# A change to a kernel

A Trainium2 kernel in raw Bass. Each change is traced through the code before it is run; then its result is given, and at the end why.

## The inputs

From the reference program:

~~~python
kernel_name = 'mk_seq_preln_d2_jaxref_r8_b128a2'
~~~

The reference program's inputs, by name, type and shape:

~~~text
L0_attn_x: float32 [4, 1024, 128]
L0_attn_Wqkv: float32 [384, 128]
L0_attn_bqkv: float32 [384]
L0_attn_Wo: float32 [128, 128]
L0_attn_bo: float32 [128]
L0_attn_wq: float32 [8]
L0_attn_wk: float32 [8]
L0_ffn_Wqkv: float32 [6, 128, 3072]
L0_ffn_q_scale: float32 [6, 64]
L0_ffn_k_scale: float32 [6, 64]
L0_ffn_Wo: float32 [6, 1024, 128]
L0_ffn_ln_g: float32 [6, 128]
L0_ffn_ln_b: float32 [6, 128]
L0_ffn_W1: float32 [6, 128, 682]
L0_ffn_b1: float32 [6, 682]
L0_ffn_W2: float32 [6, 341, 128]
L0_ffn_b2: float32 [6, 128]
L1_attn_Wc_down: float32 [128, 64]
L1_attn_Wq_up: float32 [64, 128]
L1_attn_Wkv_up: float32 [64, 16]
L1_attn_Wc_proj: float32 [128, 128]
L1_ffn_w_gate: float32 [352, 128]
L1_ffn_w_up: float32 [352, 128]
L1_ffn_w_down: float32 [128, 352]
~~~

## The kernel

This version passes the check below. Parts that the changes do not touch are left out, as marked.

~~~python
import numpy as np
import concourse.bass as bass
from concourse import mybir
from contextlib import ExitStack
F32 = mybir.dt.float32
BF16 = mybir.dt.bfloat16
ALU = mybir.AluOpType
ACT = mybir.ActivationFunctionType
AX = mybir.AxisListType
ds = bass.ds
P = 128
BATCH, SEQ = 4, 1024
TOK = BATCH * SEQ
CH = 512
NCH = TOK // CH
HEADS, HD = 16, 8
GRP = 4
NGRP = HEADS // GRP
QT = SEQ // P
PARTS = 3
STACK = PARTS * PARTS * HD
KROWS = 96
NEG = -1.0e30
LN_EPS, RMS_EPS = 1e-5, 1e-6
def alloc(ctx, nc, tag):
    taken = []
    def sb(name, shape, dt=F32):
        return ctx.enter_context(nc.sbuf_tensor(f"{tag}_{name}", shape, dt))
    def ps(name, shape, dt=F32):
        return ctx.enter_context(nc.psum_tensor(f"{tag}_{name}", shape, dt))
    def sem(name):
        taken.append(nc.alloc_semaphore(f"{tag}_{name}"))
        return taken[-1]
# ... lines 34 to 37 left out
    def sem2(name):
        return [sem(f"{name}{u}") for u in range(2)]
    return sb, ps, sem, sem2
# ... lines 41 to 44 left out
def load_residual(nc, x_t, XR):
    with ExitStack() as ctx:
        sb, ps, sem, sem2 = alloc(ctx, nc, "in")
        x_loaded = sem("x_loaded")
# ... lines 49 to 54 left out
def store_residual(nc, out_t, XR):
    with ExitStack() as ctx:
        sb, ps, sem, sem2 = alloc(ctx, nc, "out")
        out_stored = sem("out_stored")
# ... lines 59 to 64 left out
def project_heads(nc, tag, XR, ident, ones, ones_mean, w, q_parts, k_parts, v_rows):
    rms = "wq" in w
    KF = P if rms else HD
    LAT = 64
    with ExitStack() as ctx:
        sb, ps, sem, sem2 = alloc(ctx, nc, tag)
# ... lines 71 to 80 left out
        hml = sb("hml", [P, 2, PARTS, 2, CH], BF16)
# ... lines 82 to 94 left out
        else:
            w_down = sb("w_down", [P, LAT])
            w_q = sb("w_q", [LAT, P])
            w_kv = sb("w_kv", [LAT, 2 * HD])
# ... lines 99 to 103 left out
        w_loaded, mhalf_set = sem("w_loaded"), sem("mhalf_set")
# ... lines 105 to 118 left out
        def _(sp):
            if rms:
                sp.dma_start(w_sb[:, :], w["Wqkv_t"]).then_inc(w_loaded, 16)
                sp.dma_start(bias[:, 0:1], w["bqkv"][0:P, :]).then_inc(w_loaded, 16)
                sp.dma_start(bias[:, 1:2], w["bqkv"][P:2 * P, :]).then_inc(w_loaded, 16)
                sp.dma_start(vbias[:, :], w["bv_row"].to_broadcast([P, P])).then_inc(w_loaded, 16)
                sp.dma_start(head_mean[:, :], w["head_mean"]).then_inc(w_loaded, 16)
                sp.dma_start(gain[:, 0:1], w["wq"]).then_inc(w_loaded, 16)
                sp.dma_start(gain[:, 1:2], w["wk"]).then_inc(w_loaded, 16)
            else:
                sp.dma_start(w_down[:, :], w["w_down"]).then_inc(w_loaded, 16)
                sp.dma_start(w_q[:, :], w["w_q"]).then_inc(w_loaded, 16)
                sp.dma_start(w_kv[:, :], w["w_kv"]).then_inc(w_loaded, 16)
            with sp.Fori(0, NCH // 2) as cc:
                for u in range(2):
                    cols = ds((2 * cc + u) * CH, CH)
                    sp.wait_ge(vn_ready[u], cc + 1)
                    sp.dma_start(v_rows[cols, :].rearrange("(t p) f -> p t f", p=P), vn[:, u]).then_inc(v_stored[u], 16)
                for u in range(2):
                    cols = ds((2 * cc + u) * CH, CH)
                    stores = [(dst[:, :, cols].rearrange("a f n -> f a n"), hml[0:rows, u, :, s, :])
                              for (s, rows), dst in zip(sides, (q_parts, k_parts))]
# ... lines 141 to 148 left out
        def _(pe):
            pe.wait_ge(w_loaded, 16 * n_w)
            with pe.Fori(0, NCH // 2) as cc:
# ... lines 152 to 174 left out
                for u in range(2):
# ... lines 176 to 181 left out
                    else:
                        pe.wait_ge(lat_ready[u], cc + 1)
                        pe.matmul(pQ[u][:, :], w_q[:, :], lat[:, u], start=True, stop=True)
                        pe.matmul(pK[u][0:HD, :], w_kv[:, 0:HD], lat[:, u], start=True, stop=True)
                        for t in range(CH // P):
                            mm = pe.matmul(pV[u][:, t * HD:(t + 1) * HD], lat[:, u, t * P:(t + 1) * P],
                                           w_kv[:, HD:2 * HD], start=True, stop=True)
# ... lines 189 to 199 left out
        def _(dve):
            dve.wait_ge(w_loaded, 16 * n_w)
            with dve.Fori(0, NCH // 2) as cc:
# ... lines 203 to 225 left out
                if rms:
# ... lines 227 to 229 left out
                    for u in range(2):
# ... lines 231 to 233 left out
                        dve.tensor_copy(rinv_wide[:, u].rearrange("p s t (h d) -> p (s t h) d", d=HD),
                                        bcast_last(rinv[:, u], HD)).then_inc(wide_ready[u], 1)
# ... lines 236 to 241 left out
                for u in range(2):
                    dve.wait_ge(hi_ready[u], cc + 1)
                    for s, rows in sides:
                        mm = dve.tensor_tensor(rest[0:rows, u, s], qkn[0:rows, u, s], hml[0:rows, u, 0, s], ALU.subtract)
                    mm.then_inc(rest_ready[u], 1)
                for u in range(2):
                    dve.wait_ge(mid_ready[u], cc + 1)
                    for s, rows in sides:
                        mm = dve.tensor_tensor(hml[0:rows, u, 2, s], rest[0:rows, u, s], hml[0:rows, u, 1, s], ALU.subtract)
                    mm.then_inc(lo_ready[u], 1)
        @block.scalar
        def _(act):
            act.wait_ge(w_loaded, 16 * n_w)
            with act.Fori(0, NCH // 2) as cc:
# ... lines 256 to 262 left out
                for u in range(2):
# ... lines 264 to 271 left out
                    else:
                        act.activation(qkn[:, u, 0], pQ[u][:, :], ACT.Copy, scale=float(HD) ** -0.5)
                        act.activation(qkn[0:HD, u, 1], pK[u][0:HD, :], ACT.Copy).then_inc(qkn_ready[u], 1)
                for u in range(2):
                    act.wait_ge(parts_stored[u], 16 * 2 * cc)
                    act.wait_ge(qkn_ready[u], cc + 1)
                    for s, rows in sides:
                        mm = act.activation(hml[0:rows, u, 0, s], qkn[0:rows, u, s], ACT.Copy)
                    mm.then_inc(hi_ready[u], 1)
                for u in range(2):
                    act.wait_ge(rest_ready[u], cc + 1)
                    for s, rows in sides:
                        mm = act.activation(hml[0:rows, u, 1, s], rest[0:rows, u, s], ACT.Copy)
                    mm.then_inc(mid_ready[u], 1)
        @block.gpsimd
        def _(pool):
            pool.memset(mhalf[:, :], -0.5).then_inc(mhalf_set, 1)
            pool.wait_ge(mhalf_set, 1)
            with pool.Fori(0, NCH // 2) as cc:
# ... lines 291 to 293 left out
def attend(nc, tag, XR, ident, w, q_parts, k_parts, v_rows, causal, many_keys):
    KH = GRP if many_keys else 1
# ... lines 296 to 298 left out
    max_units = []
    for j in range(GRP):
        for qt in range(QT):
            for kh in range(NQH):
                width = min(CH, (qt + 1) * P - kh * CH) if causal else CH
                if width > 0:
                    max_units.append((j, qt, kh, width))
    NU, NM = len(units), len(max_units)
    STEPS = BATCH * NGRP
    with ExitStack() as ctx:
        sb, ps, sem, sem2 = alloc(ctx, nc, tag)
        QS = sb("QS", [KROWS, NGRP, GRP, SEQ], BF16)
        KS = sb("KS", [KROWS, NGRP, KH, SEQ], BF16)
        VS = sb("VS", [P, NGRP, QT, KH, 32])
        ones_row = sb("ones_row", [PARTS, KH, SEQ], BF16)
        zero_row = sb("zero_row", [PARTS, GRP, SEQ], BF16)
        PT = sb("PT", [P, 4, 2, CH])
        row_max = sb("row_max", [P, GRP * QT, NQH])
        neg_max = sb("neg_max", [P, GRP * QT])
        shift = sb("shift", [GRP * QT, P])
        shift_rest = sb("shift_rest", [GRP * QT, P])
        shift_parts = sb("shift_parts", [GRP * QT, PARTS, P], BF16)
        z_sb = sb("z_sb", [P, 2, NQH, CH])
        NDEN = GRP * SEQ // P
        den = sb("den", [P, NDEN])
        den_inv = sb("den_inv", [P, NDEN])
        inv_rows = sb("inv_rows", [P, NQH, CH])
        ZN = sb("ZN", [P, NGRP, SEQ])
        spread_den = sb("spread_den", [P, P])
        wo = sb("wo", [P, NGRP, P])
        bo = sb("bo", [P, 1])
        if causal:
            mask_f = sb("mask_f", [P, 2, P])
            mask = sb("mask", [P, 2, P], BF16)
            ident_b = sb("ident_b", [P, P], BF16)
        pS = [ps(f"pS{v}", [P, 2, CH]) for v in range(2)]
# ... lines 335 to 341 stand in the diff
        shift_t, shift_copied, shift_hi, shift_r, shift_mid, shift_done = (
            sem(n) for n in ("shift_t", "shift_c", "shift_hi", "shift_r", "shift_mid", "shift_done"))
        scores, exps, pv_done = sem("scores"), sem("exps"), sem("pv_done")
        z_copied, den_placed, inv_ready, inv_placed, inv_spread, zn_ready = (
            sem(n) for n in ("z_copied", "den_placed", "inv_ready", "inv_placed", "inv_spread", "zn_ready"))
        wo_ps, wo_added, rows_set = sem("wo_ps"), sem("wo_added"), sem("rows_set")
        block = ctx.enter_context(nc.Block())
        LAST = BATCH - 1
        def batches(eng, body):
            body(0, True, False)
            with eng.Fori(1, LAST) as b:
                body(b, False, False)
            body(LAST, False, True)
        @block.sync
        def _(sp):
            sp.dma_start(wo[:, :, :], w["wo_pad"]).then_inc(w_loaded, 16)
            sp.dma_start(spread_den[:, :], w["spread_den"]).then_inc(w_loaded, 16)
            if causal:
# ... lines 360 to 380 stand in the diff
                                 ).then_inc(v_loaded[v], 16)
            def place_shift(g, n):
                v = g
                sp.wait_ge(shift_done, n + 1)
# ... lines 385 to 393 stand in the diff
                    r = 32 * j + HD
                    sp.dma_start(den[32 * j:32 * j + 32, :], z_sb[r:r + 1, g % 2].rearrange("o h (p n) -> o (h p) n", n=NDEN)
                                 ).then_inc(den_placed, 16)
                sp.wait_ge(inv_ready, n + 1)
                for j in range(GRP):
                    r = 32 * j + HD
                    sp.dma_start(inv_rows[r:r + 1].rearrange("o h (p n) -> o (h p) n", n=NDEN), den_inv[32 * j:32 * j + 32, :]
                                 ).then_inc(inv_placed, 16)
            def body(b, first, last):
                for g in range(NGRP):
                    n = b * NGRP + g
                    if g > 0 or not first:
                        invert((g - 1) % NGRP, n - 1)
                        if g == 0 or not last:
                            sp.wait_ge(pv_done, n * NU)
                            load(b + 1 if g > 0 else b, (g - 1) % NGRP)
                    if not (last and g == NGRP - 1):
                        place_shift((g + 1) % NGRP, n + 1)
                if last:
                    invert(NGRP - 1, b * NGRP + NGRP - 1)
            batches(sp, body)
        def spread(pe, b, n, qh):
            pe.wait_ge(inv_placed, 16 * GRP * (n + 1))
            pe.wait_ge(zn_ready, n * NQH + qh)
            pe.wait_ge(wo_added, NQH * b)
            pe.matmul(pX[:, :], spread_den[:, :], inv_rows[:, qh], start=True, stop=True).then_inc(inv_spread, 1)
        AT_INVERT, AT_HALF = NM // 5, [NM // 2, 5 * NM // 8]
        AT_WO = [3 * NM // 4, 7 * NM // 8]
        def project(pe, b, c):
            pe.wait_ge(zn_ready, NQH * NGRP * (b + 1))
            pe.wait_ge(wo_added, NQH * b + c)
            for g in range(NGRP):
                mm = pe.matmul(pX[:, :], wo[:, g], ZN[:, g, c * CH:(c + 1) * CH], start=(g == 0), stop=(g == NGRP - 1))
            mm.then_inc(wo_ps, 1)
# ... lines 428 to 435 stand in the diff
                    spread(pe, before[0], before[2], AT_HALF.index(i))
                if before and before[1] == NGRP - 1 and i in AT_WO:
                    project(pe, before[0], AT_WO.index(i))
                pe.wait_ge(max_read, n * NM + max(i - 1, 0))
                diag = causal and (qt + 1) * P - kh * CH <= CH
                mm = pe.matmul(pM[m][:, 0:width], QS[:, v, j, qt * P:(qt + 1) * P],
                               KS[:, v, j if many_keys else 0, kh * CH:kh * CH + width], start=True, stop=not diag)
                if diag:
                    mm = pe.matmul(pM[m][:, width - P:width], ident_b[:, :], mask[:, 1], start=False, stop=True)
                mm.then_inc(max_scores, 1)
                yield 1
            pe.wait_ge(neg_ready, n + 1)
            pe.transpose(pM[0][0:GRP * QT, 0:P], neg_max[:, :], ident[:, :]).then_inc(shift_t, 1)
            yield 1
# ... lines 450 to 456 stand in the diff
                pass
            def step(b, g, n, ahead, before):
                v = g
                pe.wait_ge(shift_placed[v], 48 * (b + 1))
                pe.wait_ge(v_loaded[v], 16 * KH * (b + 1))
                maxima = max_pass(pe, *ahead, before) if ahead else iter(())
                per = -(-NM // NU) + 1
                def some_maxima(k):
                    for _ in range(k):
                        next(maxima, None)
                def pv(i):
                    qh, kt = units[i]
                    c0 = first_col[qh, kt]
                    if kt == 0:
                        pe.wait_ge(z_copied, n * NQH + qh)
                    last_kt = i + 1 == NU or units[i + 1][0] != qh
                    pe.wait_ge(exps, 2 * (n * NU + i) + 2)
                    for j in range(GRP):
                        slot = (2 * i + j // 2) % 4
                        mm = pe.matmul(pZ[32 * j:32 * j + 32, c0:CH], VS[:, v, kt, j if many_keys else 0, :],
                                       PT[:, slot, j % 2, c0:CH], start=(kt == 0), stop=last_kt)
                    mm.then_inc(pv_done, 1)
                for i, (qh, kt) in enumerate(units):
                    c0 = first_col[qh, kt]
                    q0 = qh * CH + c0
                    diag = causal and kt * P >= qh * CH
                    for h in range(2):
                        pe.wait_ge(exps, 2 * n * NU + max(2 * i + h - 1, 0))
                        for k in range(2):
                            j = 2 * h + k
                            mm = pe.matmul(pS[h][:, k, c0:CH], KS[:, v, j if many_keys else 0, kt * P:(kt + 1) * P],
                                           QS[:, v, j, q0:(qh + 1) * CH], start=True, stop=not diag)
                            if diag:
                                mm = pe.matmul(pS[h][:, k, c0:c0 + P], ident_b[:, :], mask[:, 0], start=False, stop=True)
                        mm.then_inc(scores, 1)
                        some_maxima(per // 4)
# ... lines 493 to 498 left out
                    some_maxima(per // 4)
                for _ in maxima:
                    pass
                pv(NU - 1)
            def body(b, first, last):
                for g in range(NGRP):
                    n = b * NGRP + g
                    ahead = None if last and g == NGRP - 1 else (b + (g + 1) // NGRP, (g + 1) % NGRP, n + 1)
                    before = None if first and g == 0 else (b if g > 0 else b - 1, (g - 1) % NGRP, n - 1)
                    step(b, g, n, ahead, before)
                if last:
                    for qh in range(NQH):
                        spread(pe, b, n, qh)
                    for c in range(NQH):
                        project(pe, b, c)
            batches(pe, body)
        @block.scalar
        def _(act):
            def body(b, first, last):
                for g in range(NGRP):
                    n = b * NGRP + g
                    def copy_z(qh):
                        act.wait_ge(pv_done, n * NU + max(i for i, u in enumerate(units) if u[0] == qh) + 1)
                        act.activation(z_sb[:, g % 2, qh], pZ[:, :], ACT.Copy).then_inc(z_copied, 1)
                    if not (first and g == 0):
                        act.wait_ge(zn_ready, (n - 1) * NQH)
                    for i, (qh, kt) in enumerate(units):
                        c0 = first_col[qh, kt]
                        for h in range(2):
                            act.wait_ge(pv_done, n * NU + max(i - 1, 0))
                            act.wait_ge(scores, 2 * (n * NU + i) + h + 1)
                            act.activation(PT[:, (2 * i + h) % 4, :, c0:CH], pS[h][:, :, c0:CH], ACT.Exp).then_inc(exps, 1)
                        if qh > 0 and kt == 0:
                            copy_z(qh - 1)
                    copy_z(NQH - 1)
            act.wait_ge(w_loaded, 48)
# ... lines 535 to 551 stand in the diff
                dve.tensor_copy(ident_b[:, :], ident[:, :]).then_inc(masks_set, 1)
            def invert(n):
                dve.wait_ge(den_placed, 16 * GRP * (n + 1))
                dve.reciprocal(den_inv[:, :], den[:, :]).then_inc(inv_ready, 1)
            def normalise(b, g, n, halves=range(NQH)):
                for qh in halves:
                    dve.wait_ge(wo_ps, NQH * b)
                    dve.wait_ge(inv_spread, n * NQH + qh + 1)
                    dve.tensor_tensor(ZN[:, g, qh * CH:(qh + 1) * CH], z_sb[:, g % 2, qh], pX[:, :], ALU.mult).then_inc(zn_ready, 1)
            def add_projection(b, c):
                cols = ds(b * SEQ + c * CH, CH)
                dve.wait_ge(wo_ps, NQH * b + c + 1)
                if causal:
                    dve.tensor_tensor(XR[:, cols], XR[:, cols], pX[:, :], ALU.add).then_inc(wo_added, 1)
                else:
                    dve.scalar_tensor_tensor(out=XR[:, cols], in0=pX[:, :], scalar=bo[:, :], in1=XR[:, cols],
                                             op0=ALU.add, op1=ALU.add).then_inc(wo_added, 1)
            def maxima(g, n, before, middle=None):
                for i, (j, qt, kh, width) in enumerate(max_units):
                    if middle and i == AT_INVERT:
                        invert(middle[2])
                    if middle and i in AT_HALF:
                        normalise(*middle, [AT_HALF.index(i)])
                    if middle and middle[1] == NGRP - 1 and i in AT_WO:
                        add_projection(middle[0], AT_WO.index(i))
                    dve.wait_ge(max_scores, n * NM + i + 1)
                    dve.tensor_reduce(row_max[:, j * QT + qt, kh:kh + 1], pM[i % 2][:, 0:width], AX.X, ALU.max).then_inc(max_read, 1)
                dve.wait_ge(max_read, (n + 1) * NM)
                dve.wait_ge(shift_t, n)
                dve.tensor_reduce(neg_max[:, :], row_max[:, :, :], AX.X, ALU.max, negate=True).then_inc(neg_ready, 1)
                dve.wait_ge(shift_t, n + 1)
                dve.tensor_copy(shift[:, :], pM[0][0:GRP * QT, 0:P]).then_inc(shift_copied, 1)
                dve.wait_ge(shift_copied, n + 1)
                if before:
                    dve.wait_ge(shift_placed[before[0]], 48 * before[1])
                dve.tensor_copy(shift_parts[:, 0], shift[:, :]).then_inc(shift_hi, 1)
# ... lines 588 to 597 left out
            def body(b, first, last):
                for g in range(NGRP):
                    n = b * NGRP + g
                    before = None if first and g == 0 else (b if g > 0 else b - 1, (g - 1) % NGRP, n - 1)
                    if not (last and g == NGRP - 1):
                        maxima((g + 1) % NGRP, n + 1, (g, b + 1), before)
                    else:
                        invert(n - 1)
                        normalise(*before)
                if last:
                    invert(n)
                    normalise(b, NGRP - 1, n)
                    for c in range(NQH):
                        add_projection(b, c)
            batches(dve, body)
def layer_norm_all(nc, tag, src, dst, ident, ones, ones_mean):
    with ExitStack() as ctx:
        sb, ps, sem, sem2 = alloc(ctx, nc, tag)
# ... lines 616 to 622 left out
        mhalf_set = sem("mhalf_set")
# ... lines 624 to 627 left out
        def _(pe):
            with pe.Fori(0, NCH // 2) as cc:
# ... lines 630 to 642 left out
        def _(dve):
            with dve.Fori(0, NCH // 2) as cc:
# ... lines 645 to 660 left out
        def _(act):
            with act.Fori(0, NCH // 2) as cc:
# ... lines 663 to 666 left out
        def _(pool):
            pool.memset(mhalf[:, :], -0.5).then_inc(mhalf_set, 1)
            pool.wait_ge(mhalf_set, 1)
            with pool.Fori(0, NCH // 2) as cc:
# ... lines 671 to 676 left out
WIN = 32
# ... lines 678 to 686 left out
def local_transformer(nc, d, XR, ident, ones, ones_mean):
    with ExitStack() as outer:
        X = outer.enter_context(nc.sbuf_tensor("lt_X", [P, TOK], F32))
        layer_norm_all(nc, "lt_ln", XR, X, ident, ones, ones_mean)
        v_dram = nc.dram_tensor("lt_v", (WIN + TOK, INNER), F32, kind="Internal").ap()
        local_layers(nc, d, X, ident, ones, ones_mean, v_dram)
        with ExitStack() as ctx:
            sb, ps, sem, sem2 = alloc(ctx, nc, "lt_res")
            summed = sem("summed")
# ... lines 696 to 700 left out
def local_layers(nc, d, X, ident, ones, ones_mean, v_dram):
    with ExitStack() as ctx:
        sb, ps, sem, sem2 = alloc(ctx, nc, "lt")
# ... lines 704 to 750 left out
        consts_loaded, zeros_set, consts_made, zero_stored = (sem(n) for n in ("consts_l", "zeros", "consts_m", "zero_st"))
        qkv_loaded, wo_loaded, ff_loaded, gain_loaded, tab_made = (sem(n) for n in ("qkv_l", "wo_l", "ff_l", "gain_l", "tab_m"))
        first_zero, xs_ready, tile_copied = sem("first_zero"), sem("xs_ready"), sem("tile_copied")
        proj, raw_done, proj_read = sem("proj"), sem("raw_done"), sem("proj_read")
        ss_done, guarded, rn_ready, qn_ready, rot_c_ready, rot_s_ready, rot_ready = (
            sem(n) for n in ("ss_done", "guarded", "rn_r", "qn_r", "rot_c_r", "rot_s_r", "rot_r"))
        qk_t, qk_evac, prev_copied = sem("qk_t"), sem("qk_evac"), sem("prev_copied")
        sc_ready, mx_ready, sub_ready, ex_ready, dn_ready, dinv_ready = (
            sem(n) for n in ("sc_r", "mx_r", "sub_r", "ex_r", "dn_r", "dinv_r"))
        ex_tr, ex_evac, pv_ready, zn_ready = sem("ex_tr"), sem("ex_evac"), sem("pv_r"), sem("zn_r")
        z_tr, z_evac, wo_ready, x_added = sem("z_tr"), sem("z_evac"), sem("wo_r"), sem("x_added")
        v_stored, v_loaded = sem("v_stored"), sem("v_loaded")
# ... lines 763 to 767 left out
        def tiles(eng, l, body):
            def step(s, inside=False):
                body(s, l * NT + s, lambda lag: inside or lag <= s < NT + lag)
            for s in range(FILL + 1):
                step(s)
            with eng.Fori(FILL + 1, NT) as s:
# ... lines 774 to 777 left out
        def _(sp):
# ... lines 779 to 784 left out
            with sp.Fori(0, DEPTH) as l:
# ... lines 786 to 795 left out
                def body(s, n, on):
                    if on(1):
                        m = n - 1
                        halves = [(v_blk[c * 64:c * 64 + 64, w, :, c * 64:c * 64 + 64],
                                   v_dram[ds((s - 1) * P + w * WIN, 2 * WIN), :].rearrange("k (h c d) -> k h c d", c=2, d=LD)[:, :, c, :])
                                  for c in range(2) for w in range(NW)]
                        sp.compute_val(16 * (m + 1))
                        sp.compute_val(m)
                        sp.wait_ge(v_stored, 16 * (m + 1))
                        sp.wait_ge(pv_ready, m)
                        for dst, src in halves:
                            sp.dma_start(dst, src).then_inc(v_loaded, 16)
                    if on(0):
                        rows = v_dram[ds(WIN + s * P, P), :]
                        loaded = 16 * 2 * NW * (n - 1 if on(1) else n)
                        sp.compute_val(loaded)
                        sp.wait_ge(proj_read, 6 * (n + 1))
                        sp.wait_ge(v_loaded, loaded)
                        sp.dma_start(rows, v_sb[:, :]).then_inc(v_stored, 16)
                tiles(sp, l, body)
        @block.tensor
        def _(pe):
            pe.wait_ge(consts_made, 2)
            pe.wait_ge(first_zero, 1)
            with pe.Fori(0, DEPTH) as l:
# ... lines 821 to 823 left out
                def body(s, n, on):
# ... lines 825 to 898 left out
                tiles(pe, l, body)
# ... lines 900 to 933 left out
                with pe.Fori(0, PAIRS - 1) as cc:
# ... lines 935 to 937 left out
        def _(act):
            act.wait_ge(first_zero, 1)
            act.wait_ge(zeros_set, 3)
            with act.Fori(0, DEPTH) as l:
                act.wait_ge(xs_ready, BATCH * (2 * l + 1))
                act.activation(xs_tile[:, :], XS[:, 0:P], ACT.Copy).then_inc(tile_copied, 1)
                def body(s, n, on):
# ... lines 945 to 999 left out
                tiles(act, l, body)
# ... lines 1001 to 1023 left out
                with act.Fori(0, PAIRS - 1) as cc:
# ... lines 1025 to 1027 left out
        def _(pool):
# ... lines 1029 to 1035 left out
            with pool.Fori(0, DEPTH) as l:
# ... lines 1037 to 1041 left out
                def body(s, n, on):
                    if not on(0):
                        return
                    for side in range(2):
                        pool.wait_ge(guarded, 2 * n + side + 1)
                        pool.tensor_tensor(rn[:, side], ssg[:, side], mhalf[:, :].to_broadcast([P, LH]), ALU.pow).then_inc(rn_ready, 1)
                        pool.wait_ge(qn_ready, 2 * n + side + 1)
                        t = s % QT
                        tb = tab_g[:, 0, ds(t, 1), side, :].rearrange("p o n -> p (o n)")
                        pool.tensor_tensor(rot_c[:, side], qn[:, side], bcast_mid(tb, LH), ALU.mult).then_inc(rot_c_ready, 1)
                pool.wait_ge(tab_made, l + 1)
                tiles(pool, l, body)
                with pool.Fori(0, NCH // 2) as cc:
# ... lines 1055 to 1059 left out
        def _(dve):
# ... lines 1061 to 1067 left out
            with dve.Fori(0, DEPTH) as l:
# ... lines 1069 to 1072 left out
                def body(s, n, on):
# ... lines 1074 to 1104 left out
                    if on(3):
                        m = n - 3
                        dve.wait_ge(wo_ready, m + 1)
                        cols = ds((s - 3) * P, P)
                        dve.tensor_tensor(X[:, cols], X[:, cols], pZ[:, 0:P], ALU.add).then_inc(x_added, 1)
# ... lines 1110 to 1143 left out
                tiles(dve, l, body)
                dve.wait_ge(x_added, NT * (l + 1))
                shift()
                def norm(cc, k):
                    for u in range(2):
                        cols = ds((2 * cc + u) * CH, CH)
                        dve.wait_ge(f_mean[u], k + 1)
                        dve.tensor_tensor(cen[:, u], XS[:, cols], pP[u][:, :], ALU.subtract).then_inc(f_cen[u], 1)
# ... lines 1152 to 1167 left out
                def mlp(cc, k, ahead):
# ... lines 1169 to 1176 left out
                    for u in range(2):
                        cols = ds((2 * cc + u) * CH, CH)
                        dve.wait_ge(f_out[u], k + 1)
                        dve.scalar_tensor_tensor(out=X[:, cols], in0=pZ[:, u * CH:(u + 1) * CH], scalar=small[:, 6:7],
                                                 in1=X[:, cols], op0=ALU.add, op1=ALU.add).then_inc(f_added[u], 1)
# ... lines 1182 to 1184 left out
                with dve.Fori(0, PAIRS - 1) as cc:
# ... lines 1186 to 1257 left out
def fp4_vector(dve, q, k, lanes, wait_src, src, dst, wait_dst=None):
# ... lines 1259 to 1276 left out
    for bounds, last in ((BOUNDS_2, False), (BOUNDS_1, True)):
# ... lines 1278 to 1283 left out
        if not last:
# ... lines 1285 to 1300 left out
def fp4_gpsimd(pool, q, k, lanes):
    for u in lanes:
        pool.wait_ge(q.half_r[u], k + 1)
        pool.wait_ge(q.mag_r[u], k + 1)
        pool.tensor_tensor(blocks(q.unit[:, u]), blocks(q.sign[:, u]), bcast_last(q.half_scale[:, u], QB),
                           ALU.mult).then_inc(q.unit_r[u], 1)
# ... lines 1307 to 1316 left out
def quantise_weights(nc, d, ident, w_gate, w_up, w_down):
    with ExitStack() as ctx:
        sb, ps, sem, sem2 = alloc(ctx, nc, "fw")
# ... lines 1320 to 1323 left out
        loaded, transposed, evacuated = sem("loaded"), sem("transposed"), sem("evacuated")
# ... lines 1325 to 1352 left out
        def _(pool):
            fp4_gpsimd(pool, q, 0, (0, 1))
            fp4_gpsimd(pool, q, 1, (0,))
def quantise_tokens(nc, XN, ident):
    with ExitStack() as ctx:
        sb, ps, sem, sem2 = alloc(ctx, nc, "fx")
# ... lines 1359 to 1366 left out
        def _(pe):
            with pe.Fori(0, NCH // 2) as cc:
# ... lines 1369 to 1378 left out
                        mm = pe.transpose(pB[u][:, t * P:(t + 1) * P], deq[:, u, t * P:(t + 1) * P], ident[:, :])
                    mm.then_inc(back_t[u], 1)
        @block.vector
        def _(dve):
            with dve.Fori(0, NCH // 2) as cc:
                fp4_vector(dve, q, cc, (0, 1), lambda u: dve.wait_ge(x_t[u], cc + 1), lambda u: pX[u][:, :],
                           lambda u: deq[:, u], lambda u: dve.wait_ge(back_t[u], cc))
                for u in range(2):
                    dve.wait_ge(back_t[u], cc + 1)
                    dve.tensor_scalar(XN[:, ds((2 * cc + u) * CH, CH)], pB[u][:, :], 1.0, None, ALU.mult).then_inc(back[u], 1)
        @block.scalar
        def _(act):
            with act.Fori(0, NCH // 2) as cc:
                for u in range(2):
                    act.wait_ge(x_t[u], cc)
                    act.activation(x_in[:, u], XN[:, ds((2 * cc + u) * CH, CH)], ACT.Copy).then_inc(copied[u], 1)
                fp4_scalar(act, q, cc, (0, 1))
        @block.gpsimd
        def _(pool):
            with pool.Fori(0, NCH // 2) as cc:
                fp4_gpsimd(pool, q, cc, (0, 1))
def gated_mlp(nc, XR, XQ, ident, w_gate, w_up, w_down):
    with ExitStack() as ctx:
        sb, ps, sem, sem2 = alloc(ctx, nc, "fm")
        x_tile = sb("x_tile", [P, 2, P])
        silu = sb("silu", [P, 2, FI])
        h = sb("h", [P, 2, FI])
        deq = sb("deq", [P, 2, FI])
        hid = sb("hid", [P, FIT, 2, P])
        pG = [ps(f"pG{u}", [P, CH]) for u in range(2)]
        pU = [ps(f"pU{u}", [P, CH]) for u in range(2)]
        pT = [ps(f"pT{u}", [P, CH]) for u in range(2)]
        pO = ps("pO", [P, CH])
        tiles_copied, gate_up, silu_r, h_r, h_t, hid_r = (sem2(n) for n in ("tiles", "gate_up", "silu_r", "h_r", "h_t", "hid_r"))
        out_r, added = sem("out_r"), sem("added")
        q = Fp4Buffers(sb, sem2, FI)
# ... lines 1415 to 1423 stand in the diff
                for u in range(2):
                    pe.wait_ge(tiles_copied[u], i + 1)
                    pe.wait_ge(h_r[u], i)
# ... lines 1427 to 1433 stand in the diff
                    pe.wait_ge(q.done[u], i + 1)
                    pe.wait_ge(hid_r[u], i)
                    for t in range(FIT):
                        R = FIROWS[t]
                        mm = pe.transpose(pT[u][0:R, t * P:(t + 1) * P], deq[:, u, t * P:t * P + R], ident[:, :])
                    mm.then_inc(h_t[u], 1)
                for u in range(2):
                    pe.wait_ge(hid_r[u], i + 1)
                pe.wait_ge(added, i)
                for t in range(FIT):
                    R = FIROWS[t]
                    mm = pe.matmul(pO[:, 0:2 * P], w_down[0:R, t], hid[0:R, t].rearrange("p u n -> p (u n)"),
                                   start=(t == 0), stop=(t == FIT - 1))
                mm.then_inc(out_r, 1)
            pairs(pe, body)
        @block.scalar
        def _(act):
            def copy_tiles(i):
                for u in range(2):
                    act.wait_ge(gate_up[u], i)
                    act.activation(x_tile[:, u], XQ[:, ds((2 * i + u) * P, P)], ACT.Copy).then_inc(tiles_copied[u], 1)
            def gates(i):
                for u in range(2):
                    act.wait_ge(gate_up[u], i + 1)
                    act.wait_ge(h_r[u], i)
# ... lines 1459 to 1465 stand in the diff
                if not last:
                    gates(i + 1)
                act.wait_ge(out_r, i)
                for u in range(2):
                    act.wait_ge(h_t[u], i + 1)
                    for t in range(FIT):
                        R = FIROWS[t]
                        mm = act.activation(hid[0:R, t, u], pT[u][0:R, t * P:(t + 1) * P], ACT.Copy)
                    mm.then_inc(hid_r[u], 1)
# ... lines 1475 to 1494 stand in the diff
    for name, src in (("f_gate", "L1_ffn_w_gate"), ("f_up", "L1_ffn_w_up")):
        w = np.zeros((FIT * P, P), np.float32)
        w[0:FI] = f[src]
        a[name] = w.reshape(FIT, P, P).transpose(1, 0, 2).reshape(P, FIT * P)
    w = np.zeros((P, FIT * P), np.float32)
    w[:, 0:FI] = f["L1_ffn_w_down"]
    a["f_down"] = w
    return a
def host_constants():
    c = {}
    c["c_ident"] = np.eye(P, dtype=np.float32)
    c["c_ones"] = np.ones((P, P), np.float32)
    c["c_ones_mean"] = np.full((P, P), 1.0 / P, np.float32)
    heads = np.arange(P) // HD
    c["c_head_mean"] = np.where(heads[:, None] == np.arange(HEADS)[None, :], 1.0 / HD, 0.0).astype(np.float32)
    spread = np.zeros((P, P), np.float32)
    for j in range(GRP):
        spread[32 * j + HD, 32 * j:32 * j + 32] = 1.0
    c["c_spread_den"] = spread
    k, q = np.arange(P)[:, None], np.arange(P)[None, :]
    c["c_causal"] = np.stack([np.where(k > q, NEG, 0.0), np.where(q > k, NEG, 0.0)], 1).astype(np.float32)
    return c
def pad_heads(wo_t):
    out = np.zeros((GRP, 32, NGRP, P), wo_t.dtype)
    out[:, 0:HD] = wo_t.reshape(NGRP, GRP, HD, P).transpose(1, 2, 0, 3)
    return out.reshape(P, NGRP, P)
def build(nc, d, out_t):
    with ExitStack() as ctx:
        XR = ctx.enter_context(nc.sbuf_tensor("XR", [P, TOK], F32))
        ident = ctx.enter_context(nc.sbuf_tensor("ident", [P, P], F32))
        ones_mean = ctx.enter_context(nc.sbuf_tensor("ones_mean", [P, P], F32))
        ones = ctx.enter_context(nc.sbuf_tensor("ones", [P, P], F32))
        q_parts = nc.dram_tensor("q_parts", (PARTS, P, TOK), BF16, kind="Internal").ap()
        k_parts = nc.dram_tensor("k_parts", (PARTS, P, TOK), BF16, kind="Internal").ap()
        v_rows = nc.dram_tensor("v_rows", (TOK, P), F32, kind="Internal").ap()
        load_constants(nc, d, ident, ones, ones_mean)
        load_residual(nc, d["x_t"], XR)
        full_attention(nc, d, XR, ident, ones, ones_mean, q_parts, k_parts, v_rows)
        local_transformer(nc, d, XR, ident, ones, ones_mean)
        multi_query_attention(nc, d, XR, ident, ones, ones_mean, q_parts, k_parts, v_rows)
        fp4_mlp(nc, d, XR, ident, ones, ones_mean)
        store_residual(nc, out_t, XR)
def load_constants(nc, d, ident, ones, ones_mean):
    with ExitStack() as ctx:
        sb, ps, sem, sem2 = alloc(ctx, nc, "const")
        consts_loaded = sem("consts_loaded")
# ... lines 1541 to 1547 left out
def full_attention(nc, d, XR, ident, ones, ones_mean, q_parts, k_parts, v_rows):
    w = {"Wqkv_t": d["a0_wqkv_t"], "bqkv": d["a0_bqkv"], "bv_row": d["a0_bv_row"], "head_mean": d["c_head_mean"],
         "wq": d["a0_wq"], "wk": d["a0_wk"], "wo_pad": d["a0_wo_pad"], "bo": d["a0_bo"], "spread_den": d["c_spread_den"]}
    project_heads(nc, "proj0", XR, ident, ones, ones_mean, w, q_parts, k_parts, v_rows)
    attend(nc, "att0", XR, ident, w, q_parts, k_parts, v_rows, causal=False, many_keys=True)
def multi_query_attention(nc, d, XR, ident, ones, ones_mean, q_parts, k_parts, v_rows):
    w = {"w_down": d["a1_w_down"], "w_q": d["a1_w_q"], "w_kv": d["a1_w_kv"], "wo_pad": d["a1_wo_pad"],
         "causal": d["c_causal"], "spread_den": d["c_spread_den"]}
    project_heads(nc, "proj1", XR, ident, ones, ones_mean, w, q_parts, k_parts[:, 0:HD, :], v_rows[:, 0:HD])
    attend(nc, "att1", XR, ident, w, q_parts, k_parts[:, 0:HD, :], v_rows[:, 0:HD], causal=True, many_keys=False)
# ... lines 1558 to 1585 left out
~~~

## The check

Each version is built for the chip and then run in the instruction-level simulator with its race detector on. The run must end, and the outputs must be finite and agree with the reference within bounds. A version can fail by a data race, a semaphore race, a deadlock, NaN or inf, wrong values, a read of memory that it has not written, or a refusal by the build. The simulator fills memory that was never written with NaN and refuses most reads of bytes that still belong to an earlier tile. The race detector takes semaphore waits and drains, with what follows from them, as order. Queue order serves between TensorE's matmuls and transposes, except in the row-tile case below; on another engine it does not order a compute instruction's write after an earlier compute instruction's read, whatever the distance. It also counts as data races, when nothing orders them, two engines on one PSUM bank and 32-partition quadrant, reads included; two matmuls from different row tiles of one tiling mode into one bank and quadrant; and two Pool instructions in which different Q7 cores both read or both write the same 16 partitions, the cores being counted from each operand's start partition. A wait on an engine's compute instruction covers its earlier compute instructions. Most reads of SBUF or PSUM bytes last written under another tensor's name are refused, padding included.

## Change 1, to the kernel above

~~~diff
--- before.py
+++ after.py
@@ -335,7 +335,7 @@
         pM = [ps(f"pM{v}", [P, CH]) for v in range(2)]
         pZ = ps("pZ", [P, CH])
         pX = ps("pX", [P, CH])
-        w_loaded, consts_set, masks_set = sem("w_loaded"), sem("consts_set"), sem("masks_set")
+        w_loaded, consts_set, masks_set, stacks_zeroed = sem("w_loaded"), sem("consts_set"), sem("masks_set"), sem("stacks_zeroed")
         q_loaded, k_loaded, v_loaded, shift_placed = ([sem(f"{s}{g}") for g in range(NGRP)] for s in ("q_l", "k_l", "v_l", "shift_p"))
         ones_placed = sem("ones_placed")
         max_scores, max_read, neg_ready = sem("max_scores"), sem("max_read"), sem("neg_ready")
@@ -360,21 +360,25 @@
                 sp.dma_start(mask_f[:, :, :], w["causal"]).then_inc(w_loaded, 16)
             else:
                 sp.dma_start(bo[:, :], w["bo"]).then_inc(w_loaded, 16)
-            sp.wait_ge(consts_set, 3 * NGRP + 4)
-            for v in range(NGRP):
-                sp.dma_start(KS[STACK:STACK + PARTS, v], ones_row[:, :, :]).then_inc(ones_placed, 16)
-            def load(b, g):
+            def load(b, g, first=False):
                 v = g
                 cols = ds(b * SEQ, SEQ)
                 sp.dma_start(QS[STACK:STACK + PARTS, v], zero_row[:, :, :]).then_inc(q_loaded[v], 16)
                 for a in range(PARTS):
+                    rows = slice(a * PARTS * HD, (a + 1) * PARTS * HD)
                     for c in range(PARTS):
                         r = (a * PARTS + c) * HD
                         sp.dma_start(QS[r:r + HD, v],
                                      q_parts[a, g * GRP * HD:(g + 1) * GRP * HD, cols].rearrange("(j d) n -> d j n", d=HD)
                                      ).then_inc(q_loaded[v], 16)
-                        ks = (k_parts[c, g * GRP * HD:(g + 1) * GRP * HD, cols] if many_keys else k_parts[c, :, cols])
-                        sp.dma_start(KS[r:r + HD, v], ks.rearrange("(j d) n -> d j n", d=HD)).then_inc(k_loaded[v], 16)
+                        if many_keys:
+                            sp.dma_start(KS[r:r + HD, v],
+                                         k_parts[c, g * GRP * HD:(g + 1) * GRP * HD, cols].rearrange("(j d) n -> d j n", d=HD)
+                                         ).then_inc(k_loaded[v], 16)
+                    if not many_keys:
+                        sp.dma_start(KS[rows, v, 0], k_parts[:, :, cols]).then_inc(k_loaded[v], 16)
+                if first:
+                    sp.wait_ge(consts_set, 3)
                 vs = v_rows[cols, g * GRP * HD:(g + 1) * GRP * HD] if many_keys else v_rows[cols, :]
                 for j in range(KH):
                     sp.dma_start(VS[:, v, :, j, 0:HD], vs[:, j * HD:(j + 1) * HD].rearrange("(t p) d -> p t d", p=P)
@@ -385,9 +389,15 @@
                 for a in range(PARTS):
                     sp.dma_start(QS[STACK + a:STACK + a + 1, v].rearrange("o j (t q) -> o (j t) q", q=P),
                                  shift_parts[:, a, :]).then_inc(shift_placed[v], 16)
-            for g in range(NGRP):
-                load(0, g)
+            def load_first(g):
+                sp.wait_ge(stacks_zeroed, 2 * (g + 1) + 2)
+                sp.dma_start(KS[STACK:STACK + PARTS, g], ones_row[:, :, :]).then_inc(ones_placed, 16)
+                load(0, g, True)
+            load_first(0)
+            load_first(1)
             place_shift(0, 0)
+            load_first(2)
+            load_first(3)
             def invert(g, n):
                 sp.wait_ge(z_copied, NQH * (n + 1))
                 for j in range(GRP):
@@ -428,8 +438,9 @@
         def max_pass(pe, b, g, n, before=None):
             v = g
             pe.wait_ge(shift_copied, n)
-            pe.wait_ge(q_loaded[v], 160 * (b + 1))
-            pe.wait_ge(k_loaded[v], 144 * (b + 1))
+            pe.wait_ge(ones_placed, 16 * min(n + 1, NGRP) if isinstance(n, int) else 16 * NGRP)
+            pe.wait_ge(q_loaded[v], 16 * (1 + PARTS * PARTS) * (b + 1))
+            pe.wait_ge(k_loaded[v], 16 * (PARTS * PARTS if many_keys else PARTS) * (b + 1))
             for i, (j, qt, kh, width) in enumerate(max_units):
                 m = i % 2
                 if before and i in AT_HALF:
@@ -450,7 +461,6 @@
         @block.tensor
         def _(pe):
             pe.wait_ge(w_loaded, 48)
-            pe.wait_ge(ones_placed, 16 * NGRP)
             if causal:
                 pe.wait_ge(masks_set, 2)
             for _ in max_pass(pe, 0, 0, 0):
@@ -535,17 +545,17 @@
             batches(act, body)
         @block.gpsimd
         def _(pool):
-            for v in range(NGRP):
-                pool.memset(QS[:, v], 0.0).then_inc(consts_set, 1)
-                pool.memset(KS[:, v], 0.0).then_inc(consts_set, 1)
-                pool.memset(VS[:, v], 0.0).then_inc(consts_set, 1)
-            pool.memset(zero_row[:, :, :], 0.0).then_inc(consts_set, 1)
-            pool.memset(ones_row[:, :, :], 1.0).then_inc(consts_set, 1)
+            pool.memset(VS[:, :, :, :, :], 0.0).then_inc(consts_set, 1)
+            pool.wait_ge(consts_set, 1)
+            pool.memset(VS[:, :, :, :, HD:HD + 1].rearrange("p v t j o -> p (v t j) o"), 1.0).then_inc(consts_set, 1)
             pool.memset(inv_rows[:, :, :], 0.0).then_inc(consts_set, 1)
-            pool.wait_ge(consts_set, 3 * NGRP + 3)
-            pool.memset(VS[:, :, :, :, HD:HD + 1].rearrange("p v t j o -> p (v t j) o"), 1.0).then_inc(consts_set, 1)
         @block.vector
         def _(dve):
+            dve.memset(zero_row[:, :, :], 0.0).then_inc(stacks_zeroed, 1)
+            dve.memset(ones_row[:, :, :], 1.0).then_inc(stacks_zeroed, 1)
+            for v in range(NGRP):
+                dve.memset(QS[:, v], 0.0).then_inc(stacks_zeroed, 1)
+                dve.memset(KS[:, v], 0.0).then_inc(stacks_zeroed, 1)
             dve.wait_ge(w_loaded, 48)
             if causal:
                 dve.tensor_copy(mask[:, :, :], mask_f[:, :, :]).then_inc(masks_set, 1)
@@ -1415,9 +1425,10 @@
         block = ctx.enter_context(nc.Block())
         N = NT // 2
         def pairs(eng, body):
-            with eng.Fori(0, N - 1) as i:
-                body(i, False)
-            body(N - 1, True)
+            body(0, True, False)
+            with eng.Fori(1, N - 1) as i:
+                body(i, False, False)
+            body(N - 1, False, True)
         @block.tensor
         def _(pe):
             def project(i):
@@ -1427,7 +1438,7 @@
                     pe.matmul(pG[u][:, 0:FI], x_tile[:, u], w_gate[:, 0:FI], start=True, stop=True)
                     pe.matmul(pU[u][:, 0:FI], x_tile[:, u], w_up[:, 0:FI], start=True, stop=True).then_inc(gate_up[u], 1)
             project(0)
-            def body(i, last):
+            def body(i, first, last):
                 if not last:
                     project(i + 1)
                 for u in range(2):
@@ -1459,7 +1470,7 @@
                     act.activation(silu[:, u], pG[u][:, 0:FI], ACT.Silu).then_inc(silu_r[u], 1)
             copy_tiles(0)
             gates(0)
-            def body(i, last):
+            def body(i, first, last):
                 if not last:
                     copy_tiles(i + 1)
                 fp4_scalar(act, q, i, (0, 1))
@@ -1475,20 +1486,23 @@
             pairs(act, body)
         @block.gpsimd
         def _(pool):
-            pairs(pool, lambda i, last: fp4_gpsimd(pool, q, i, (0, 1)))
+            pairs(pool, lambda i, first, last: fp4_gpsimd(pool, q, i, (0, 1)))
         @block.vector
         def _(dve):
             def add_out(i):
                 cols = ds(2 * i * P, 2 * P)
                 dve.wait_ge(out_r, i + 1)
                 dve.tensor_tensor(XR[:, cols], XR[:, cols], pO[:, 0:2 * P], ALU.add).then_inc(added, 1)
-            def body(i, last):
+            def body(i, first, last):
                 for u in range(2):
                     dve.wait_ge(silu_r[u], i + 1)
                     dve.tensor_tensor(h[:, u], silu[:, u], pU[u][:, 0:FI], ALU.mult).then_inc(h_r[u], 1)
+                if not first:
+                    add_out(i - 1)
                 fp4_vector(dve, q, i, (0, 1), lambda u: dve.wait_ge(h_r[u], i + 1), lambda u: h[:, u],
                            lambda u: deq[:, u], lambda u: dve.wait_ge(h_t[u], i))
-                add_out(i)
+                if last:
+                    add_out(i)
             pairs(dve, body)
 def layout_fp4(f):
     a = {}
~~~

### Trace

**Step 1. The hunks.**
- Semaphore `stacks_zeroed` is added in `attend`.
- SP: the wait `consts_set >= 3*NGRP+4` and the leading loop of ones DMAs go. `load` gains `first`, a 24-row K load when `not many_keys`, and a wait for `consts_set` 3 before the V loads.
- SP: `load_first(0..3)` replaces the loads. Groups 2 and 3 come after `place_shift(0, 0)`.
- PE: a per-group wait on `ones_placed` sits in `max_pass`, the q/k counts are formulas, and the global wait `16 * NGRP` goes.
- Pool memsets only VS (whole, then the ones column) and inv_rows. DVE memsets zero_row, ones_row, QS and KS.
- `gated_mlp`: `pairs` peels trip 0, and DVE delays `add_out(i - 1)` into trip i.

**Step 2. Are the DVE zeroing counts right?** NGRP = 16 // 4 = 4. DVE increments after zero_row (1), ones_row (2), QS0 (3), KS0 (4), and so on to KS3 (10). `load_first(g)` waits for `2 * (g + 1) + 2`: 4, 6, 8, 10. Each wait covers both rows and QS/KS of its group. All increments come from one engine, in order. The line `sp.wait_ge(stacks_zeroed, 2 * (g + 1) + 2)` closes this. Rows 75..95 of QS and KS, which PE also reads, are zeroed before the DMAs that PE waits for, so that order follows through.

**Step 3. The Pool constants.** VS takes `consts_set` to 1, Pool waits for 1, the ones column gives 2 and inv_rows 3. SP waits for 3 before any V load and before every later DMA into inv_rows. PE waits for `v_loaded` before reading VS, and for `inv_placed` before reading inv_rows. No first read is uncovered. The whole-VS memset has a partition dim and four free dims, `[P, 4, 8, KH, 32]`. They are contiguous and reducible to one run, though whether the builder merges them is not printed, so a small risk of refusal stays. The dtype is fp32 and the memory is SBUF, both legal for Pool.

**Step 4. The merged K load.** The destination `KS[rows, v, 0]` is `[24, 1024]`; the source `k_parts[:, :, cols]` is `[3, 8, 1024]`. The element counts are both 24576. Source order c, d gives destination row `a*24 + c*8 + d`, the same as the old `r + d`. Partitions step through dim 0 of the SBUF side only, which keeps the Trainium skill's rule on DMA partition steps. The shapes differ in rank; the den DMA also pairs `[32, 32]` with `[1, 32, 32]`, although there the extra dim is 1, so this leaves a small doubt about the builder. The count is 3 DMAs = 48, and PE waits for `16 * PARTS * (b + 1)` = 48(b+1). With many keys it is 9 DMAs = 144. Q stays 16 * 10 = 160.

**Step 5. Is `ones_placed` sound as a per-group signal?** The writers are, per group, `sp.dma_start(KS[STACK:STACK + PARTS, g], ones_row...).then_inc(ones_placed, 16)`. The reader's wait in `max_pass` is `16 * min(n + 1, NGRP)`.
First pass, n = 0: PE waits for 16. SP issues `load_first(0)`: ones DMA 0, the Q/K DMAs, the wait for `consts_set` 3, and the V DMAs. Then it waits for `stacks_zeroed` 6, and `load_first(1)` issues ones DMA 1. Does anything between them wait for DMA 0 to complete? `consts_set` comes from Pool and `stacks_zeroed` from DVE; neither depends on PE or on DMA 0. The first SP wait that depends on PE is `shift_done` in `place_shift(0, 0)`, which comes after ones DMA 1 was issued.
So DMAs 0 and 1 are in flight together on one semaphore, and PE waits for half the total. The Trainium skill says that DMAs on one issuing queue do not complete in FIFO order, and that two in-flight DMAs sharing a semaphore can let a wait pass before the first has landed. Value 16 may be met by DMA 1 or by a mix.

**Step 6. Do other waits repair that?** PE also waits for `q_loaded[0]` 160 and `k_loaded[0]` 144 (48 in the second attention). These are other DMAs, onto rows 0..71 of KS and onto QS. None of them is the ones DMA that writes rows 72..74 of KS. The engine rule about strongly ordered increments is per SDMA engine; three-partition ones DMAs and eight-partition K DMAs use different engine counts. The first matmul reads `KS[:, v, ...]` over all 96 rows, these three included. The suspicion stands.

**Step 7. Later passes.** For n = 1 PE waits for 32. SP may by then have issued ones DMAs 2 and 3 after `place_shift(0, 0)`, with no wait on DMA 1. The same ambiguity recurs. For n = 2 the wait is 48 with DMA 3 outstanding. Only n >= 3 waits for all 64. The old code waited once for `16 * NGRP`, the sum of all the increments, which is unambiguous. In the loop n is not an int, and the branch gives 64.

**Step 8. Other shared DMA semaphores.** `q_loaded[v]` for batch b+1 is issued after `pv_done`, which PE reaches after consuming batch b, so each wait is for a complete set. `k_loaded` and `v_loaded` are alike. `shift_placed[v]` gets 48 per batch, all waited for. Only `ones_placed` is split.

**Step 9. Does the new SP order deadlock?** `place_shift(0, 0)` needs `shift_done` 1, hence PE's first max pass on group 0, hence Q/K/ones of group 0, all issued before. Groups 2 and 3 are issued next, before `step` for n = 1 asks for group 2. No cycle appears.

**Step 10. `gated_mlp`.** Trip 0: DVE makes h(0), skips add_out and runs fp4(0). PE runs project(0), then project(1) after h_r 1, and the matmul into pO waits for `added >= 0`. Trip 1: DVE makes h(1), then `add_out(0)` waits for `out_r` 1. That needs ACT's hid(0), which follows gates(1), which needs gate_up 2 from project(1), which needs only h_r 1. All are available before DVE's add. PE's pO in body 1 waits for added 1, given before fp4_vector(1). A middle trip i is the same with i. The last trip runs `add_out(14)` and then `add_out(15)`. Sixteen adds in all; no cycle, and pO is read before each overwrite.

**Step 11. Weighing.** The zeroing, the counts, the K layout and the MLP delay hold. Two small builder questions remain, the 5-dim memset and the rank-different DMA. The definite fault is the `ones_placed` wait for 16 while two 16-increment DMAs from unordered completions are outstanding, in the first attention's first pass. The wait itself is what different increments can meet. The forecast is a semaphore race on `ones_placed`.

Verdict before the run: it fails with a semaphore race (chance of passing: 14 in 100).

### Result

The version failed with a semaphore race.

~~~text
SemaphoreRace: SP (I-478) increments semaphore 120:att0_ones_placed from 16 to 32 and is not ordered after PE (I-1074)'s wait for it >= 16, which can be met by SP (I-452) (incremented it to 16) and also by this update: on hardware the wait may pass after either.
~~~

## Trying a fix

Step 5 found it: SP (I-452) and SP (I-478) are the ones DMAs of groups 0 and 1 on `att0_ones_placed`, and PE (I-1074) waits there for 16. Each group needs its own semaphore, which leaves the DMAs free to overlap and also mends step 7's waits.

~~~diff
--- before.py
+++ after.py
@@ -338,5 +338,5 @@
         w_loaded, consts_set, masks_set, stacks_zeroed = sem("w_loaded"), sem("consts_set"), sem("masks_set"), sem("stacks_zeroed")
         q_loaded, k_loaded, v_loaded, shift_placed = ([sem(f"{s}{g}") for g in range(NGRP)] for s in ("q_l", "k_l", "v_l", "shift_p"))
-        ones_placed = sem("ones_placed")
+        ones_placed = [sem(f"ones_p{g}") for g in range(NGRP)]
         max_scores, max_read, neg_ready = sem("max_scores"), sem("max_read"), sem("neg_ready")
         shift_t, shift_copied, shift_hi, shift_r, shift_mid, shift_done = (
@@ -392,5 +392,5 @@
             def load_first(g):
                 sp.wait_ge(stacks_zeroed, 2 * (g + 1) + 2)
-                sp.dma_start(KS[STACK:STACK + PARTS, g], ones_row[:, :, :]).then_inc(ones_placed, 16)
+                sp.dma_start(KS[STACK:STACK + PARTS, g], ones_row[:, :, :]).then_inc(ones_placed[g], 16)
                 load(0, g, True)
             load_first(0)
@@ -439,5 +439,5 @@
             v = g
             pe.wait_ge(shift_copied, n)
-            pe.wait_ge(ones_placed, 16 * min(n + 1, NGRP) if isinstance(n, int) else 16 * NGRP)
+            pe.wait_ge(ones_placed[v], 16)
             pe.wait_ge(q_loaded[v], 16 * (1 + PARTS * PARTS) * (b + 1))
             pe.wait_ge(k_loaded[v], 16 * (PARTS * PARTS if many_keys else PARTS) * (b + 1))
~~~

Each semaphore now receives one increment of 16, so the wait for 16 can only be met by the DMA that wrote that group's ones rows. Three more semaphores are allocated per attention, likely within the limit. The larger risk is a hidden fault: in `gated_mlp` DVE now rewrites `h` before `add_out` waits for `out_r`, so its order after the earlier reads rests on left-out waits in `fp4_vector`. Chance of passing: 80 in 100.

The patched version passed the check.

The run confirms that no reader meets another group's increment any more; the patched version was not run on a chip. The patch cures the fault and keeps the overlap of the ones DMAs, giving up only three more semaphores per attention. The forecast's worry about `h` rested on left-out waits in `fp4_vector`; the run reported no race there. No run tested the `gated_mlp` hunks alone.

## Why change 1 failed

The deciding rule is in the message, and the DMA page of the Trainium skill agrees: completion is not FIFO, so in-flight DMAs sharing a semaphore can satisfy a wait early. Before the change PE waited once for `16 * NGRP`, the full sum.

The effect on a chip was not run. In the max pass KS rows 72 to 74 meet the zeros of `zero_row`, so stale zeros change nothing. But the n = 0 scores multiply them by the placed shift, so a late DMA there would drop the shift. By the DMA page that is unlikely here: ones DMA 0 covers three partitions and so uses engines 0 to 2, the later eight-partition Q DMAs use engines 0 to 7, and their strongly ordered increments land after earlier writes from the same engines.

The trace in hindsight. The forecast of a semaphore race was right, and step 5 decided it. Step 6 rightly found that `q_loaded` and `k_loaded` count other DMAs, and step 7's values 32, 48 and 64 recount. Its words "eight-partition K DMAs" hold for the first attention only: in the second, each K DMA writes 24 rows from a source whose slowest dim is 3, so it uses three engines, as a ones DMA does.

Step 10 is false in "which needs only h_r 1": `project(1)` also waits for `tiles_copied[u]` to reach 2, which `copy_tiles(1)` supplies, so no cycle results. Its trips 14 and 15 rest on `NT` = 32, whose definition is left out.

The patched version keeps the VS memset with four free dims and the K load of `[24, 1024]` from `[3, 8, 1024]`, so both builder doubts of steps 3 and 4 are settled as accepted.

To carry over. When one up-front wait for the sum of several DMAs on a shared semaphore is split into growing partial waits, check for each partial value whether a later DMA's increment is ordered after that wait, or after the increments that the wait counts. If it is ordered after neither, give it such an order or a semaphore of its own.
